# Rebalancing of start-up and early-tile work between the Pool, Vector and Sync engines in the fused attention and MoE kernel

A Trainium2 kernel in raw Bass, reviewed for correctness before it was run.

## The reference

~~~python
import numpy as np
import jax
import jax.numpy as jnp
def _softmax(x, axis=-1):
    return jax.nn.softmax(x, axis=axis)
def _gelu(x):
    return jax.nn.gelu(x, approximate=True)
def _silu(x):
    return jax.nn.silu(x)
def _sigmoid(x):
    return jax.nn.sigmoid(x)
def _layernorm(x, axis=-1, eps=1e-05):
    m = jnp.mean(x, axis=axis, keepdims=True)
    v = jnp.var(x, axis=axis, keepdims=True)
    return (x - m) / jnp.sqrt(v + eps)
def _scatter_add(tgt, idx, src, axis=0):
    return tgt.at[idx].add(src)
def _segment_sum(src, seg, n):
    return jax.ops.segment_sum(src, seg, n)
kernel_name = 'mk_xattn_ffn_d1_seqx_r4_0aba3b'
def setup_inputs(seed: int=0):
    np.random.seed(seed)
    _w = jnp.asarray
    def _rec_inputs():
        import jax
        import jax.numpy as jnp
        _rk = jax.random.key(seed)
        x = -0.000125 + 0.9999 * jax.random.normal(jax.random.fold_in(_rk, 1), (32, 128, 256), jnp.float32)
        _lenS = 128 - jax.random.randint(jax.random.fold_in(_rk, 7), (32,), 0, max(1, 128 // 4) + 1, jnp.int32)
        _lenS2 = 128 - jax.random.randint(jax.random.fold_in(_rk, 8), (32,), 0, max(1, 128 // 4) + 1, jnp.int32)
        _ctx_1024P = jax.random.normal(jax.random.fold_in(_rk, 11), (32, 16, 256), jnp.float32)
        _ctx_1024c = jax.random.dirichlet(jax.random.fold_in(_rk, 511), 0.3 * jnp.ones((16,), jnp.float32), (32, 128))
        _ctx_1024t = jnp.einsum('bsk,bkd->bsd', _ctx_1024c, _ctx_1024P)
        _ctx_1024t = _ctx_1024t * jax.lax.rsqrt(jnp.mean(jnp.square(_ctx_1024t)) + 1e-12) * 0.953939
        ctx_1024 = -1.52775e-05 + 0.999936 * (_ctx_1024t + 0.3 * jax.random.normal(jax.random.fold_in(_rk, 611), (32, 128, 256), jnp.float32))
        return (x, ctx_1024)
    x, ctx_1024 = _rec_inputs()
    def _L0_xattn_setup():
        import jax, jax.numpy as jnp
        import numpy as np
        NUM_HEADS = 16
        key = jax.random.key(seed)
        ks = jax.random.split(key, 11)
        B, S, DIN, DOUT = (8, 1024, 256, 256)
        def xavier(k, shape):
            fan_in, fan_out = (shape[1], shape[0])
            limit = float(np.sqrt(6.0 / (fan_in + fan_out)))
            return jax.random.uniform(k, shape, jnp.float32, -limit, limit)
        return {'q': jax.random.normal(ks[0], (B, S, DIN), jnp.float32), 'k': jax.random.normal(ks[1], (B, S, DIN), jnp.float32), 'v': jax.random.normal(ks[2], (B, S, DIN), jnp.float32), 'Wq': xavier(ks[3], (DOUT, DIN)), 'bq': jnp.zeros((DOUT,), jnp.float32), 'Wk': xavier(ks[4], (DOUT, DIN)), 'bk': jnp.zeros((DOUT,), jnp.float32), 'Wv': xavier(ks[5], (DOUT, DIN)), 'bv': jnp.zeros((DOUT,), jnp.float32), 'Wd': xavier(ks[6], (DOUT, DOUT)), 'bd': jnp.zeros((DOUT,), jnp.float32)}
    _L0_xattn_all = _L0_xattn_setup()
    _L0_xattn_in = {k: v for k, v in _L0_xattn_all.items() if k in ('Wq', 'bq', 'Wk', 'bk', 'Wv', 'bv', 'Wd', 'bd')}
    del _L0_xattn_all
    def _L0_ffn_setup():
        import jax, jax.numpy as jnp
        import numpy as np
        B, T, E, C, H, G = (2, 512, 8, 256, 512, 16)
        key = jax.random.key(seed)
        ks = jax.random.split(key, 7)
        return {'hidden_states': jax.random.normal(ks[0], (B, T, C), jnp.float32), 'w_red': jax.random.normal(ks[1], (C, G), jnp.float32) * 0.02, 'wg': jax.random.normal(ks[2], (E, G), jnp.float32), 'W1': jax.random.normal(ks[3], (E, C, H), jnp.float32) * 0.02, 'b1': jax.random.normal(ks[4], (E, H), jnp.float32) * 0.02, 'W2': jax.random.normal(ks[5], (E, H, C), jnp.float32) * 0.02, 'b2': jax.random.normal(ks[6], (E, C), jnp.float32) * 0.02}
    _L0_ffn_all = _L0_ffn_setup()
    _L0_ffn_in = {k: v for k, v in _L0_ffn_all.items() if k in ('w_red', 'wg', 'W1', 'b1', 'W2', 'b2')}
    del _L0_ffn_all
    return {'x': x, 'ctx_1024': ctx_1024, 'L0_xattn_Wq': _L0_xattn_in['Wq'], 'L0_xattn_bq': _L0_xattn_in['bq'], 'L0_xattn_Wk': _L0_xattn_in['Wk'], 'L0_xattn_bk': _L0_xattn_in['bk'], 'L0_xattn_Wv': _L0_xattn_in['Wv'], 'L0_xattn_bv': _L0_xattn_in['bv'], 'L0_xattn_Wd': _L0_xattn_in['Wd'], 'L0_xattn_bd': _L0_xattn_in['bd'], 'L0_ffn_w_red': _L0_ffn_in['w_red'], 'L0_ffn_wg': _L0_ffn_in['wg'], 'L0_ffn_W1': _L0_ffn_in['W1'], 'L0_ffn_b1': _L0_ffn_in['b1'], 'L0_ffn_W2': _L0_ffn_in['W2'], 'L0_ffn_b2': _L0_ffn_in['b2']}
def reference(x, ctx_1024, L0_xattn_Wq, L0_xattn_bq, L0_xattn_Wk, L0_xattn_bk, L0_xattn_Wv, L0_xattn_bv, L0_xattn_Wd, L0_xattn_bd, L0_ffn_w_red, L0_ffn_wg, L0_ffn_W1, L0_ffn_b1, L0_ffn_W2, L0_ffn_b2):
    import jax
    import jax.numpy as jnp
    def _L0_xattn_ref(q, k, v, Wq, bq, Wk, bk, Wv, bv, Wd, bd):
        import jax, jax.numpy as jnp
        import numpy as np
        NUM_HEADS = 16
        B = q.shape[0]
        H = NUM_HEADS
        O = Wq.shape[0]
        D = O // H
        query = q @ Wq.T + bq
        key_p = k @ Wk.T + bk
        value = v @ Wv.T + bv
        query = query.reshape(B, -1, H, D)
        key_p = key_p.reshape(B, -1, H, D)
        value = value.reshape(B, -1, H, D)
        logits = jnp.einsum('bsid,bsjd->bsij', query, key_p) / jnp.sqrt(jnp.float32(D))
        attn = jax.nn.softmax(logits, axis=-1)
        out = jnp.einsum('bsij,bsjd->bsid', attn, value)
        out = jnp.transpose(out, (0, 2, 1, 3)).reshape(B, -1, O)
        return out @ Wd.T + bd
    def _L0_ffn_ref(hidden_states, w_red, wg, W1, b1, W2, b2):
        import jax, jax.numpy as jnp
        import numpy as np
        B, T, E, C, H, G = (2, 512, 8, 256, 512, 16)
        b, t, c = hidden_states.shape
        x = hidden_states.reshape(-1, c)
        x_red = x @ w_red
        wg_n = wg / jnp.maximum(jnp.linalg.norm(wg, axis=1, keepdims=True), 0.0001)
        logits = x_red @ wg_n.T
        gates = jax.nn.softmax(logits, axis=1)
        scores = jnp.max(gates, axis=1)
        idx = jnp.argmax(gates, axis=1)
        h = jnp.einsum('nc,ech->neh', x, W1) + b1[None]
        h = jnp.take_along_axis(h, idx[:, None, None], axis=1)[:, 0, :]
        h = jax.nn.gelu(h, approximate=False)
        o = jnp.einsum('nh,ehc->nec', h, W2) + b2[None]
        o = jnp.take_along_axis(o, idx[:, None, None], axis=1)[:, 0, :]
        o = o * scores[:, None]
        return o.reshape(b, t, c)
    x = x + _L0_xattn_ref(_layernorm(x, axis=-1), ctx_1024, ctx_1024, L0_xattn_Wq, L0_xattn_bq, L0_xattn_Wk, L0_xattn_bk, L0_xattn_Wv, L0_xattn_bv, L0_xattn_Wd, L0_xattn_bd)
    x = x + _L0_ffn_ref(_layernorm(x, axis=-1), L0_ffn_w_red, L0_ffn_wg, L0_ffn_W1, L0_ffn_b1, L0_ffn_W2, L0_ffn_b2)
    return x
_drawn_inputs = setup_inputs
def setup_inputs(seed=0):
    import zlib
    import numpy as np
    out = dict(_drawn_inputs(seed))
    spreads = {'L0_xattn_bq': (0.0, 0.1),
     'L0_xattn_bk': (0.0, 0.283),
     'L0_xattn_bv': (0.0, 0.1),
     'L0_xattn_bd': (0.0, 0.1)}
    factors = {'L0_ffn_w_red': 4.191,
     'L0_ffn_wg': 4.185,
     'L0_ffn_W1': 4.169,
     'L0_ffn_b1': 8.0,
     'L0_ffn_W2': 4.045,
     'L0_ffn_b2': 8.0}
    for name, (base, spread) in spreads.items():
        noise = np.random.default_rng([zlib.crc32(name.encode()), seed]).standard_normal(out[name].shape)
        drawn = base * np.exp(spread * noise) if base else spread * noise
        out[name] = jnp.asarray(drawn.astype(out[name].dtype))
    for name, factor in factors.items():
        out[name] = (out[name] * factor).astype(out[name].dtype)
    return out
~~~

## The kernel before

This version passed the check below.

Parts that the change does not touch are left out, as marked.

~~~python
import concourse.bass as bass
from concourse import mybir
from contextlib import ExitStack
P = 128
C = 256
NH = 16
HD = C // NH
NT = 32
NTOK = NT * P
NE = 8
HID = 512
NG = 16
KC = C // P
KH = HID // P
NS = NT + NE - 1
NSP = NS + 1
ROW = 2 * C + 4
BW = 4 * C
EPS = 1e-5
HALF = NH // 2
W1W = KC * HID + KH
PVH = [(0, 5), (5, 9), (9, 13), (13, 16)]
FOLD = (2, 0, 0, 0)
PVD, PVG = range(len(PVH) - 1), len(PVH) - 1
class Tile:
    def __init__(self, unroll, i, c):
        self.unroll, self.i, self.c, self.par = unroll, i, c, c % 2
    def at(self, k=0):
        return self.c + k if self.i is None else self.i * self.unroll + (self.c + k)
    def slot(self, ring):
        return self.c % ring
    def turn(self, k=0, ring=2):
        n = self.c // ring + k
        return n if self.i is None else self.i * (self.unroll // ring) + n
def build(nc, x, ctx_in, Wq, bq, Wk, bk, Wv, bv, Wd, bd, w_red, wg, W1, b1, W2, b2, out):
    f32, bf16, i32 = mybir.dt.float32, mybir.dt.bfloat16, mybir.dt.int32
    ALU, ACT, AX = mybir.AluOpType, mybir.ActivationFunctionType, mybir.AxisListType.X
    attn_scr = nc.dram_tensor("attn_scr", [NT, NH, P, HD], f32, kind="Internal").ap()
    row_scr = nc.dram_tensor("row_scr", [NTOK, ROW], f32, kind="Internal").ap()
    bias_scr = nc.dram_tensor("bias_scr", [3, BW], bf16, kind="Internal").ap()
    NB = BW
    es = ExitStack()
    with es:
        def sb(name, shape, dt=f32):
            return es.enter_context(nc.sbuf_tensor(name, shape, dt))
        sems = {}
        def sem(name):
            if name not in sems:
                sems[name] = es.enter_context(nc.semaphore(name))
            return sems[name]
        w1b = sb("w1b", [P, NE, W1W])
        b2b = sb("b2b", [P, NE * C])
        w1f = w1b[:, :, :].rearrange("p e n -> p (e n)")
        w2 = sb("w2", [P, NE * KH * C])
        wT = sb("wT", [P, KC, 4 * C])
        brow = sb("brow", [P, NB], bf16)
        ones = sb("ones", [P, P], bf16)
        ident = sb("ident", [P, P])
        gate = sb("gate", [P, KC, NE])
        w1s = [sb(f"w1s{k}", [P, W1W]) for k in range(2)]
        half = sb("half", [P, 1])
        half8 = sb("half8", [P, NE])
        tri = sb("tri", [P, P], bf16)
        io_e = sb("io_e", [P, NT, NE])
        io_m = sb("io_m", [P, NE, NT])
        io_r = sb("io_r", [P, P, NT // 2], bf16)
        io_k = sb("io_k", [P, NSP, NT // 2], bf16)
        io_n = sb("io_n", [P, NT], bf16)
        pid = sb("pid", [P, 1])
        seg = sb("seg", [P, NE, NT])
        one8 = sb("one8", [P, NE])
        xt = [sb(f"xt{k}", [P, C]) for k in range(2)]
        ct = [sb(f"ct{k}", [P, C]) for k in range(2)]
        xr = [sb(f"xr{k}", [P, C]) for k in range(2)]
        ar = [sb(f"ar{k}", [P, C]) for k in range(2)]
        xn = sb("xn", [P, C])
        xcT = sb("xcT", [P, 4, P])
        q = [sb(f"q{k}", [P, C]) for k in range(2)]
        kk = [sb(f"kk{k}", [P, C]) for k in range(2)]
        prod = [sb(f"prod{k}", [P, HALF, C]) for k in range(2)]
        pv = [sb(f"pv{k}", [P, b_ - a_, C]) for k, (a_, b_) in enumerate(PVH)]
        vs = [sb(f"vs{k}", [P, C]) for k in range(2)]
        lg = sb("lg", [P, NH, NH])
        pr = sb("pr", [P, NH, NH])
        mx = sb("mx", [P, NH])
        sm = sb("sm", [P, NH])
        rsm = sb("rsm", [P, NH])
        ao = [sb(f"ao{k}", [P, NH, HD]) for k in range(2)]
        aoT = sb("aoT", [P, KC, P])
        x2T = sb("x2T", [P, KC, P])
        cat = [sb(f"cat{k}", [P, ROW]) for k in range(2)]
# ... lines 92 to 99 left out
        def bank(name):
            return es.enter_context(nc.psum_tensor(name, [P, 512], f32))
# ... lines 102 to 104 left out
        def on_engine(name):
            return programs[name].append
        def done(inst, ev, by=1):
            return inst.then_inc(sem(ev), by)
        def need(eng, ev, n):
            if not isinstance(n, int) or n > 0:
                eng.wait_ge(sem(ev), n)
        wst4 = sb("wst4", [P, 4, KC, C])
        wst = [wst4[:, w, :, :] for w in range(4)]
        NR = NB // P
# ... lines 115 to 118 left out
        wgT = sb("wgT", [NG, NE])
        wgb = sb("wgb", [P, NE * NG])
        wgs = sb("wgs", [P, NE * NG])
        nr2, nrm, nri = (sb(n, [P, NE]) for n in ("nr2", "nrm", "nri"))
        warm = sb("warm", [P, 2])
        b1s = sb("b1s", [NE * KH, P])
        BIASES = ((bq, 0), (bk, C), (bv, 2 * C), (bd, 3 * C))
# ... lines 126 to 129 left out
        def _(eng):
# ... lines 131 to 136 left out
            need(eng, "pad0", 1)
            done(eng.dma_start(wrp[:, :, 0:NG], w_red.rearrange("(a p) g -> p a g", p=P)), "ld_g", 16)
            done(eng.dma_start(wgb[:, :], wg.rearrange("e g -> (e g)").rearrange("(o n) -> o n", o=1)
                               .broadcast_to((P, NE * NG))), "ld_g", 16)
            with nc.allow_non_contiguous_dma("wg transposed, 128 elements"):
                done(eng.dma_start(wgT[:, :], wg.rearrange("e g -> g e")), "ld_g", 16)
            done(eng.dma_start(b1s[:, :], b1.rearrange("e (k p) -> (e k) p", p=P)), "ld_b1", 16)
            need(eng, "brow0", 1)
# ... lines 145 to 148 left out
        @on_engine("scalar")
        def _(eng):
            load_biases(eng, BIASES[2:])
            need(eng, "filled", 1)
            eng.activation(warm[:, 0:1], half[:, :], ACT.Exp)
        @on_engine("gpsimd")
        def _(eng):
            eng.memset(ident[:, :], 0.0)
            eng.memset(half[:, :], -0.5)
            eng.memset(half2[:, :], -0.5)
            eng.memset(eps2[:, :], EPS)
            eng.memset(nm[:, :], 0.0)
            eng.memset(va[:, :], 0.0)
            eng.memset(ve[:, :], 1.0)
            eng.memset(tri[:, :], 0.0)
            done(eng.memset(seg[:, :, :], 1.0), "filled")
            need(eng, "filled", 1)
            done(eng.affine_select(out=ident[:, :], in_=ident[:, :], compare_op=ALU.not_equal, fill=1.0,
                                   base=0, pattern=[[-1, P]], channel_multiplier=1), "ident")
            done(eng.memset(wrp[:, :, :], 0.0), "pad0")
            done(eng.memset(brow[:, :], 0.0), "brow0")
            done(eng.memset(ones[:, :], 1.0), "ones")
        def constants(eng):
            eng.affine_select(out=tri[:, :], in_=tri[:, :], compare_op=ALU.is_gt, fill=-1.0, base=0,
                              pattern=[[1, P]], channel_multiplier=-1)
            eng.memset(seg[:, :, 0:1], 0.0)
            eng.memset(one8[:, :], 1.0)
            for t, pattern, base, per in ((io_e[:, :, :], [[0, NT], [-1, NE]], NE, 0),
                                          (io_m[:, :, :], [[0, NE], [P, NT]], 0, 0),
                                          (io_r[:, :, :], [[1, P], [0, NT // 2]], 0, 0),
                                          (io_k[:, :, :], [[1, NSP], [0, NT // 2]], 0, 0),
                                          (io_n[:, :], [[1, NT]], 0, 0), (pid[:, :], [[0, 1]], 0, 1)):
                eng.iota(t, pattern, base=base, channel_multiplier=per, allow_small_or_imprecise_dtypes=True)
            done(eng.memset(half8[:, :], -0.5), "const")
        def gate_parts(eng):
            need(eng, "ld_g", 48)
            done(eng.tensor_tensor(wgs[:, :], wgb[:, :], wgb[:, :], ALU.mult), "gsq")
            need(eng, "gsq", 1)
            done(eng.tensor_reduce(nr2[:, :], wgs[:, :].rearrange("p (e g) -> p e g", e=NE), AX, ALU.add), "nr2")
            need(eng, "nr2", 1)
            done(eng.tensor_scalar(nrm[:, :], nr2[:, :], 1e-8, None, ALU.max), "nmax")
            need(eng, "wrt", 1)
            done(eng.tensor_copy(wrT[:, :, :], bY[:, 0:C].rearrange("p (a c) -> p a c", a=KC)), "wrTs")
            done(eng.tensor_copy(w1b[:, :, KC * HID:], bY[:, C:C + NE * KH].rearrange("p (e k) -> p e k", e=NE)),
                 "b1T")
        def fold_gate(eng):
            need(eng, "gpow", 1)
            need(eng, "gmm", 1)
            done(eng.tensor_tensor(gate[:, :, :], bG[:, 0:KC * NE].rearrange("p (a e) -> p a e", a=KC),
                                   nri[:, :].unsqueeze(1).broadcast_to((P, KC, NE)), ALU.mult), "gate")
            for k in range(2):
                done(eng.memset(cat[k][:, 2 * C:ROW], 0.0), "cat0")
        @on_engine("vector")
        def _(eng):
            need(eng, "ld_b", 16 * len(BIASES))
            done(eng.tensor_copy(bsp[:, 0, :], bst[:, :]), "bpart")
            need(eng, "bpart", 1)
            done(eng.tensor_tensor(bres[:, :], bst[:, :], bsp[:, 0, :], ALU.subtract), "bpart")
            need(eng, "bpart", 2)
            done(eng.tensor_copy(bsp[:, 1, :], bres[:, :]), "bpart")
            need(eng, "bpart", 3)
            done(eng.tensor_tensor(bres2[:, :], bres[:, :], bsp[:, 1, :], ALU.subtract), "bpart")
            need(eng, "bpart", 4)
            done(eng.tensor_copy(bsp[:, 2, :], bres2[:, :]), "bsplit")
            for w in range(4):
                need(eng, "wtr", w + 1)
                done(eng.tensor_copy(wT[:, :, w * C:(w + 1) * C],
                                     wbank[w][:, :].rearrange("p (a c) -> p a c", a=KC)), "wT")
        wbank = (bO, bKV[0], bKV[1], bA)
        def gate_transposes(eng):
            need(eng, "ld_g", 48)
            for a in range(KC):
                eng.transpose(bY[:, a * P:(a + 1) * P], wrp[:, a, :], ident[:, :])
            need(eng, "ld_b1", 16)
            done(eng.transpose(bY[:, C:C + NE * KH], b1s[:, :], ident[0:NE * KH, 0:NE * KH]), "wrt")
        def gate_products(eng):
            need(eng, "wrTs", 1)
            for a in range(KC):
                i_ = eng.matmul(bG[:, a * NE:(a + 1) * NE], wrT[0:NG, a, :], wgT[:, :], start=True, stop=True)
            done(i_, "gmm")
        @on_engine("tensor")
        def _(eng):
            need(eng, "ident", 1)
            for w in range(4):
                need(eng, f"ld_w{w}", 16)
                for a in range(KC):
                    for c in range(KC):
                        i_ = eng.transpose(wbank[w][:, c * C + a * P:c * C + (a + 1) * P],
                                           wst[w][:, a, c * P:(c + 1) * P], ident[:, :])
                done(i_, "wtr")
            need(eng, "wT", 4)
        LAGS, FIRST = 6, 8
        def steps(eng, body, total, first, lags, unroll=2, lead=0):
            def step(i, c):
                def on(lag):
                    n = Tile(unroll, i, c - lag)
                    return n if i is not None or 0 <= c - lag < total else None
                body(on)
            last = first + (total - lead - first) // unroll * unroll
            for c in range(first):
                step(None, c)
            with eng.Fori(0, (last - first) // unroll) as i:
                for u in range(unroll):
                    step(i, first + u)
            for c in range(last, total + lags):
                step(None, c)
        @on_engine("sync")
        def _(eng):
            def experts(e):
                done(eng.dma_start(w1b[:, e, 0:KC * HID].rearrange("p (k h) -> p k h", k=KC),
                                   W1[e].rearrange("(k p) h -> p k h", p=P)), "ld_moe", 16)
                done(eng.dma_start(w2[:, e * KH * C:(e + 1) * KH * C].rearrange("p (k c) -> p k c", k=KH),
                                   W2[e].rearrange("(k p) c -> p k c", p=P)), "ld_moe", 16)
            def body(on):
                nxt, a, e, c, g = on(-1), on(0), on(3), on(4), on(6)
                if g:
                    need(eng, "score", g.at(1))
                    done(eng.dma_start(row_scr[bass.ds(g.at() * P, P), :], cat[g.par][:, :]),
                         f"st_r{g.par}", 16)
                if nxt:
                    need(eng, "xn", nxt.at(-1))
                    done(eng.dma_start(xt[nxt.par][:, :], x[nxt.at()]), f"ld_x{nxt.par}", 16)
                    need(eng, "tr_c", nxt.at(-1))
                    done(eng.dma_start(ct[nxt.par][:, :], ctx_in[nxt.at()]), f"ld_c{nxt.par}", 16)
                if c:
                    need(eng, "x2", c.at(-1))
                    done(eng.dma_start(xr[c.par][:, :], x[c.at()]), f"ld_xr{c.par}", 16)
                if e:
                    need(eng, "onorm", e.at(1))
                    done(eng.dma_start(attn_scr[e.at()].rearrange("i t d -> t i d"), ao[e.par][:, :, :]),
                         f"st_a{e.par}", 16)
                    need(eng, f"st_a{e.par}", e.turn(1) * 16)
                    need(eng, "tr_a", e.at(-1))
                    done(eng.dma_start(ar[e.par][:, :], attn_scr[e.at()]
                                       .rearrange("i (a b) d -> (i a) (b d)", b=NH)), f"ld_a{e.par}", 16)
                if a and a.i is None and 2 * a.c < NE:
                    experts(2 * a.c)
                    experts(2 * a.c + 1)
                    if a.c == 0:
                        done(eng.dma_start(b2b[:, :], b2.rearrange("e c -> (e c)")
                                           .rearrange("(o n) -> o n", o=1).broadcast_to((P, NE * C))), "ld_moe", 16)
            steps(eng, body, NT, FIRST, LAGS, lead=1)
            for k in range(2):
                need(eng, f"st_r{k}", NT // 2 * 16)
        def products(eng, n, h):
            if h == 0 or (n.i is None and n.c == 0):
                need(eng, "kcp", n.at(1))
            need(eng, f"qkred{h}", n.at(0))
            done(eng.tensor_tensor(
                prod[h][:, :, :].rearrange("p i (j d) -> p i j d", j=NH),
                q[n.par][:, h * HALF * HD:(h + 1) * HALF * HD].rearrange("p (i d) -> p i d", d=HD)
                .unsqueeze(2).broadcast_to((P, HALF, NH, HD)),
                kk[n.par][:, :].rearrange("p (j d) -> p j d", d=HD)
                .unsqueeze(1).broadcast_to((P, HALF, NH, HD)), ALU.mult), f"qk{h}")
        def on_dve(n):
            return n.i is None and n.c == 0
        ORDER = (1, 0, PVG, 2)
        def pv_mult(eng, b, g):
            lo, hi = PVH[g]
            need(eng, f"pvm{g}", b.at(0))
            done(eng.tensor_tensor(
                pv[g][:, :, :].rearrange("p j (i d) -> p j i d", i=NH),
                vs[b.par][:, lo * HD:hi * HD].rearrange("p (j d) -> p j d", d=HD)
                .unsqueeze(2).broadcast_to((P, hi - lo, NH, HD)),
                pr[:, :, lo:hi].rearrange("p i j -> p j i")
                .unsqueeze(3).broadcast_to((P, hi - lo, NH, HD)), ALU.mult),
                f"pvx{g}" if FOLD[g] else f"pv{g}")
        @on_engine("gpsimd")
        def _(eng):
            def body(on):
                a, d = on(0), on(5)
                if a or d:
                    turn = a.at(1) if a else d.at(6)
                    if a:
                        need(eng, "ve0", a.at(1))
                        need(eng, "xn", a.at(0))
                    if d:
                        need(eng, "ve1", d.at(1))
                        need(eng, "x2n", d.at(0))
                    done(eng.tensor_tensor(rs[:, :], ve[:, :], half2[:, :], ALU.pow), "rs")
                if a and a.i is None and a.c == 0:
                    constants(eng)
                v, b = on(1), on(2)
                if v:
                    products(eng, v, 0)
                    if v.i is None and v.c == 1:
                        need(eng, "nmax", 1)
                        need(eng, "const", 1)
                        done(eng.tensor_tensor(nri[:, :], nrm[:, :], half8[:, :], ALU.pow), "gpow")
                if b:
                    need(eng, "vcp", b.at(1))
                    need(eng, "exp", b.at(1))
                    pv_mult(eng, b, PVG)
                if v and not on_dve(v):
                    products(eng, v, 1)
            steps(eng, body, NT, FIRST, LAGS)
        @on_engine("vector")
        def _(eng):
            def body(on):
                a, v, b, e, c, d, g = (on(k) for k in range(LAGS + 1))
                def fold(n, g):
                    k, m = FOLD[g], PVH[g][1] - PVH[g][0]
                    need(eng, f"pvx{g}", n.at(1))
                    done(eng.tensor_tensor(pv[g][:, 0:k, :], pv[g][:, 0:k, :], pv[g][:, m - k:m, :], ALU.add),
                         f"pv{g}")
                def qk_sum(h):
                    need(eng, f"qk{h}", b.at(1))
                    done(eng.tensor_reduce(lg[:, h * HALF:(h + 1) * HALF, :],
                                           prod[h][:, :, :].rearrange("p i (j d) -> p i j d", j=NH),
                                           AX, ALU.add), f"qkred{h}")
                if v and on_dve(v):
                    products(eng, v, 1)
                    gate_parts(eng)
                if b:
                    qk_sum(0)
                    qk_sum(1)
                if g:
                    need(eng, "gexp", g.at(1))
                    done(eng.reciprocal(cat[g.par][:, 2 * C:2 * C + 1], gs[:, :]), "score")
                if b:
                    need(eng, "qkred1", b.at(1))
                    done(eng.tensor_reduce(mx[:, :], lg[:, :, :], AX, ALU.max), "mx")
                if e:
                    need(eng, "sm", e.at(1))
                    need(eng, "onorm", e.at(0))
                    done(eng.reciprocal(rsm[:, :], sm[:, :]), "rsm")
                if b:
                    need(eng, "mx", b.at(1))
                    done(eng.tensor_tensor(lg[:, :, :], lg[:, :, :],
                                           mx[:, :].unsqueeze(2).broadcast_to((P, NH, NH)),
                                           ALU.subtract), "lsub")
                if e:
                    need(eng, f"pvm{ORDER[-1]}", e.at(1))
                    need(eng, f"st_a{e.par}", e.turn(0) * 16)
                    need(eng, "rsm", e.at(1))
                    done(eng.tensor_tensor(ao[e.par][:, :, :], bO[:, 0:C].rearrange("p (i d) -> p i d", i=NH),
                                           rsm[:, :].unsqueeze(2).broadcast_to((P, NH, HD)), ALU.mult), "onorm")
                if b:
                    need(eng, "vcp", b.at(1))
                    need(eng, "exp", b.at(1))
                    pv_mult(eng, b, 1)
                    need(eng, "rsm", b.at(0))
                    done(eng.tensor_reduce(sm[:, :], pr[:, :, :], AX, ALU.add), "sm")
                    pv_mult(eng, b, 0)
                if c:
                    need(eng, f"ld_xr{c.par}", c.turn(1) * 16)
                    need(eng, "wd", c.at(1))
                    need(eng, f"st_r{c.par}", c.turn(0) * 16)
                    done(eng.tensor_tensor(cat[c.par][:, C:2 * C], bY[:, 0:C], xr[c.par][:, :], ALU.add), "x2")
                if b:
                    fold(b, 0)
                if d:
                    need(eng, "glg", d.at(1))
                    done(eng.tensor_reduce(gm[:, :], bG[:, C:C + NE], AX, ALU.max), "gm")
                if b:
                    pv_mult(eng, b, 2)
                if d:
                    need(eng, "gm", d.at(1))
                    done(eng.tensor_scalar(glog[:, d.at(), :], bG[:, C:C + NE], gm[:, :], None,
                                           ALU.subtract), "gsub")
                if a and a.i is None and a.c == 4:
                    fold_gate(eng)
            steps(eng, body, NT, FIRST, LAGS)
        @on_engine("scalar")
        def _(eng):
# ... lines 414 to 434 left out
            def body(on):
                a, v, b, c, d, g = (on(k) for k in (0, 1, 2, 4, 5, 6))
                if a and (a.i is not None or a.c == 0 or a.c >= FIRST):
                    front(a)
                if g:
# ... lines 440 to 451 left out
                if v:
                    need(eng, "kv", v.at(1))
                    need(eng, f"pv{PVD[-1]}", v.at(-1))
                    need(eng, f"pv{PVG}", v.at(-1))
                    done(eng.activation(vs[v.par][:, :], bKV[v.par][:, C:2 * C], ACT.Copy), "vcp")
                if c:
# ... lines 458 to 466 left out
                if b:
                    need(eng, "lsub", b.at(1))
                    need(eng, f"pv{PVD[-1]}", b.at(0))
                    need(eng, f"pv{PVG}", b.at(0))
                    done(eng.activation(pr[:, :, :], lg[:, :, :], ACT.Exp, scale=HD ** -0.5), "exp")
                if a:
                    need(eng, "tr_in", a.at(1))
                    need(eng, "kv", a.at(0))
                    done(eng.activation(xcT[:, :, :], bT[:, :].rearrange("p (a c) -> p a c", a=4),
                                        ACT.Copy), "xcT")
                    if a.i is None and a.c + 1 < FIRST:
                        front(Tile(a.unroll, None, a.c + 1))
                if a:
                    need(eng, "qq", a.at(1))
# ... lines 481 to 484 left out
                if c:
                    need(eng, "x2", c.at(1))
                    moments(c, 1, cat[c.par][:, C:2 * C])
            steps(eng, body, NT, FIRST, LAGS)
            eng.activation(warm[:, 1:2], half[:, :], ACT.Gelu)
        @on_engine("tensor")
        def _(eng):
            def bias(dst, off, n):
                return eng.matmul(dst, ones[:, :], brow[:, off:off + n], start=True, stop=False)
            def body(on):
                a, b, c, d = (on(k) for k in (0, 2, 4, 5))
                def pv_sum(g):
                    need(eng, f"pv{g}", b.at(1))
                    heads = PVH[g][1] - PVH[g][0] - FOLD[g]
                    for j in range(heads):
                        i_ = eng.matmul(bO[:, 0:C], ident[:, :], pv[g][:, j, :],
                                        start=(g == ORDER[0] and j == 0), stop=(g == ORDER[-1] and j == heads - 1))
                    done(i_, f"pvm{g}")
                if c:
# ... lines 504 to 516 left out
                if d:
                    need(eng, "x2n", d.at(1))
                    need(eng, "gsub", d.at(0))
                    if d.i is None and d.c == 0:
                        need(eng, "gate", 1)
                    for k in range(KC):
# ... lines 523 to 530 left out
                if c:
                    need(eng, "x2", c.at(0))
                    if c.i is None and c.c == 0:
                        need(eng, "b1T", 1)
                    bias(bY[:, 0:C], 3 * C, C)
                if a:
                    need(eng, "qcp", a.at(0))
                    if a.i is None and a.c == 0:
                        need(eng, "ld_br", 16)
                        need(eng, "ones", 1)
# ... lines 541 to 556 left out
                if a:
# ... lines 558 to 564 left out
                    done(i_, "kv")
                    if a.i is None and a.c == 0:
                        gate_transposes(eng)
                    if a.i is None and a.c == 1:
                        gate_products(eng)
                if b:
                    need(eng, "onorm", b.at(0))
                    for g in ORDER:
                        pv_sum(g)
            steps(eng, body, NT, FIRST, LAGS)
        def fl(t):
            return t[:, :, :].rearrange("p a b -> p (a b)")
        r0, r1 = fl(prod[0]), fl(prod[1])
        oh = sb("oh", [P, NT, NE], bf16)
        idg = sb("idg", [P, NSP], i32)
        ids = sb("ids", [P, NSP], i32)
        texp = sb("texp", [P, NSP], i32)
        key = r0[:, 1024:1280].rearrange("p (n e) -> p n e", e=NE)
        top = r0[:, 1280:1280 + NT]
# ... lines 584 to 592 left out
        posr = r1[:, 800:832].bitcast(bf16)[:, 0:NT]
        posk = r1[:, 832:864].bitcast(bf16)[:, 0:NT]
        pint = r1[:, 864:896].bitcast(i32)
        pir = r1[:, 896:928].bitcast(i32)
        pik = r1[:, 928:960].bitcast(i32)
        tcmp = r1[:, 960:960 + NSP * NE].rearrange("p (k e) -> p k e", e=NE)
        tsum = r1[:, 1280:1280 + NSP]
        tmin = r1[:, 1320:1320 + NSP]
        inv = r1[:, 1360:1360 + NSP]
        emp = r1[:, 1400:1400 + NSP]
        inv2 = r1[:, 1440:1440 + NSP]
        selr = [pv[k][:, 0:4, :].rearrange("p a b -> p (a b)").bitcast(bf16)
                .rearrange("p (r n) -> p r n", r=P) for k in range(2)]
        selk = [t.bitcast(bf16)[:, 0:16 * 3 * NSP].rearrange("p (w k n) -> p w k n", w=3, k=NSP)
                for t in (fl(pv[2]), w1s[0][:, 0:KC * HID])]
        @on_engine("vector")
        def _(eng):
            steps_ = [0]
            def then(i_):
                steps_[0] += 1
                done(i_, "rv")
                need(eng, "rv", steps_[0])
            need(eng, "const", 1)
            need(eng, "gsub", NT)
            then(eng.scalar_tensor_tensor(key, glog[:, :, :], 0.0, io_e[:, :, :], ALU.is_ge, ALU.mult))
            then(eng.tensor_reduce(top, key, AX, ALU.max))
            done(eng.tensor_tensor(oh[:, :, :], key, top.unsqueeze(2).broadcast_to((P, NT, NE)),
                                   ALU.is_equal), "oh")
            need(eng, "cnt", 1)
            then(eng.tensor_tensor_scan(inc.rearrange("p e n -> p (e n)"), seg[:, :, :].rearrange("p e n -> p (e n)"),
                                        bT[:, 0:NT * NE], 0.0, ALU.mult, ALU.add))
            then(eng.tensor_tensor(gtm, inc[:, :, NT - 1:NT].broadcast_to((P, NE, NT)), io_m[:, :, :], ALU.is_gt))
            then(eng.tensor_reduce(til, gtm, AX, ALU.add))
            then(eng.tensor_tensor_scan(tinc, one8[:, :], til, 0.0, ALU.mult, ALU.add))
            then(eng.tensor_tensor(texc, tinc, til, ALU.subtract))
            then(eng.scalar_tensor_tensor(exc, texc.unsqueeze(2).broadcast_to((P, NE, NT)), float(P), inc,
                                          ALU.mult, ALU.add))
            then(eng.tensor_tensor(slot, bQ[:, 0:NT * NE].rearrange("p (e n) -> p e n", e=NE), exc, ALU.add))
            then(eng.tensor_tensor(slot, slot, ohe, ALU.mult))
            then(eng.tensor_reduce(pos, slot.rearrange("p e n -> p n e"), AX, ALU.add))
            then(eng.tensor_copy(pint, pos))
            then(eng.tensor_scalar(pir, pint, P - 1, None, ALU.bitwise_and))
            then(eng.tensor_scalar(pik, pint, P.bit_length() - 1, None, ALU.logical_shift_right))
            then(eng.tensor_copy(posr, pir))
            then(eng.tensor_copy(posk, pik))
            NH2 = NT // 2
            for k in range(2):
                n = slice(k * NH2, (k + 1) * NH2)
                done(eng.tensor_tensor(selr[k], io_r[:, :, :], posr[:, n].unsqueeze(1).broadcast_to((P, P, NH2)),
                                       ALU.is_equal), "selr")
                then(eng.tensor_tensor(selk[k][:, 0, :, :], io_k[:, :, :],
                                       posk[:, n].unsqueeze(1).broadcast_to((P, NSP, NH2)), ALU.is_equal))
                done(eng.tensor_scalar(selk[k][:, 1, :, :], selk[k][:, 0, :, :], pid[:, :], None, ALU.mult), "selp")
                done(eng.tensor_tensor(selk[k][:, 2, :, :], selk[k][:, 0, :, :],
                                       io_n[:, n].unsqueeze(1).broadcast_to((P, NSP, NH2)), ALU.mult), "selk")
            then(eng.tensor_tensor(tcmp, tinc.unsqueeze(1).broadcast_to((P, NSP, NE)),
                                   io_k[:, :, 0:1].broadcast_to((P, NSP, NE)), ALU.is_le))
            then(eng.tensor_reduce(tsum, tcmp, AX, ALU.add))
            then(eng.tensor_scalar(tmin, tsum, float(NE - 1), None, ALU.min))
            done(eng.tensor_copy(texp[:, :], tmin), "texp")
            need(eng, "invmm", 1)
            then(eng.tensor_copy(inv2, bO[:, NSP:2 * NSP]))
            done(eng.scalar_tensor_tensor(idg[:, :], bO[:, 2 * NSP:3 * NSP], float(P), inv2, ALU.mult, ALU.add), "idg")
            then(eng.scalar_tensor_tensor(inv, bO[:, 2 * NSP:3 * NSP], float(P), inv2, ALU.mult, ALU.add))
            then(eng.tensor_scalar(emp, bO[:, 0:NSP], -float(NTOK), float(NTOK), ALU.mult, ALU.add))
            done(eng.tensor_tensor(ids[:, :], emp, inv, ALU.add), "ids")
        @on_engine("tensor")
        def _(eng):
            need(eng, "oh", 1)
            need(eng, "const", 1)
            need(eng, "xcT", NT)
            need(eng, "qcp", NT)
            need(eng, "onorm", NT)
            eng.matmul(bQ[:, 0:NT * NE], tri[:, :], ohe, start=True, stop=True)
            done(eng.matmul(bT[:, 0:NT * NE], ones[:, :], ohe, start=True, stop=True), "cnt")
            for n in range(NT):
                k = n // 16
                if n % 16 == 0:
                    need(eng, "selk", k + 1)
                i_ = eng.matmul(bO[:, 0:3 * NSP], selr[k][:, :, n % 16],
                                selk[k][:, :, :, n % 16].rearrange("p w k -> p (w k)"),
                                start=(n == 0), stop=(n == NT - 1))
            done(i_, "invmm")
        RB, FIRSTB, LAGSB = 4, 8, 4
# ... lines 677 to 684 left out
        WARM = 11
        bH, bX, bYB = bKV, [bT, bQ], [bY, bG]
        @on_engine("gpsimd")
        def _(eng):
            def hold(k):
                eng.tensor_tensor(held[:, k:k + 1], half[:, :], half[:, :], ALU.add)
            need(eng, "idg", 1)
            for k in range(2):
                need(eng, f"st_r{k}", NT // 2 * 16)
            def body(on):
# ... lines 695 to 699 left out
                if c:
                    if c.i is None and c.c == 0:
                        need(eng, "ids", 1)
                    k, at = c.slot(RB), eng.snap(c.at())
                    need(eng, f"sca{k}", c.turn(0, RB) * 16)
                    done(eng.tensor_copy(isc[k][:, :], ids[:, bass.ds(at, 1)]), "isc")
                if a:
# ... lines 707 to 709 left out
                    hold(0)
                    done(eng.indirect_dma_start(gr[k][:, :], None, row_scr,
                                                bass.IndirectOffsetOnAxis(ap=ig[k][:, :], axis=0)),
                         f"gat{k}", 16)
                if c:
# ... lines 715 to 718 left out
                    done(eng.indirect_dma_start(out, bass.IndirectOffsetOnAxis(ap=isc[k][:, :], axis=0),
                                                yo[k][:, :], None, bounds_check=NTOK - 1,
                                                oob_is_err=False), f"sca{k}", 16)
            steps(eng, body, NS, FIRSTB, LAGSB, RB)
# ... lines 723 to 725 left out
        def _(eng):
# ... lines 727 to 730 left out
            for _ in range(WARM):
                eng.matmul(bA[:, :], ones[:, :], brow[:, 0:2 * C], start=True, stop=True)
            def body(on):
                x_, a, b = on(1), on(2), on(3)
# ... lines 735 to 775 left out
        def _(eng):
            need(eng, "texp", 1)
            need(eng, "ld_moe", 16 * (2 * NE + 1))
            def body(on):
                x_, b = on(1), on(3)
                if x_:
                    ex = eng.value_load(texp[0:1, bass.ds(x_.at(), 1)], min_val=0, max_val=NE - 1)
                    need(eng, "gel", x_.at(-1))
                    done(eng.tensor_scalar(w1s[x_.par][:, :], w1f[:, bass.ds(ex * W1W, W1W)], 1.0, None,
                                           ALU.mult), "w1s")
                    need(eng, "gtr", x_.at(1))
                    need(eng, "up", x_.at(-1))
                    done(eng.tensor_copy(gT[x_.par][:, :, :],
                                         bX[x_.par][:, 0:C].rearrange("p (a c) -> p a c", a=KC)), "gT")
                if b:
# ... lines 791 to 793 left out
                    done(eng.tensor_tensor(yb[b.par][:, :], bYB[b.par][:, 0:C], b2b[:, bass.ds(eb * C, C)],
                                           ALU.add), "yb")
                    need(eng, "yb", b.at(1))
                    need(eng, f"sca{k}", b.turn(0, RB) * 16)
                    done(eng.scalar_tensor_tensor(yo[k][:, :], yb[b.par][:, :], gr[k][:, 2 * C:2 * C + 1],
                                                  gr[k][:, C:2 * C], ALU.mult, ALU.add), "yo")
            steps(eng, body, NS, FIRSTB, LAGSB, RB)
        block = es.enter_context(nc.Block())
# ... lines 802 to 805 left out
_INS = ["x", "ctx_1024", "L0_xattn_Wq", "L0_xattn_bq", "L0_xattn_Wk", "L0_xattn_bk", "L0_xattn_Wv",
        "L0_xattn_bv", "L0_xattn_Wd", "L0_xattn_bd", "L0_ffn_w_red", "L0_ffn_wg", "L0_ffn_W1",
        "L0_ffn_b1", "L0_ffn_W2", "L0_ffn_b2"]
def kernel(**inputs):
# ... lines 810 to 814 left out
    for name in _INS:
        a = np.ascontiguousarray(inputs[name])
        arrays[f"in_{name}"] = a
        args.append(nc.dram_tensor(f"in_{name}", a.shape, mybir.dt.from_np(a.dtype), kind="ExternalInput").ap())
    out = nc.dram_tensor("out", [NTOK, C], mybir.dt.float32, kind="ExternalOutput").ap()
    build(nc, *args, out)
    r = run_bass_kernel_spmd(nc, [arrays], core_ids=[0])
    return r.results[0]["out"].reshape(NT, P, C)
~~~

## The change

The change shortens the ramp of the attention pipeline. Pool writes two narrow iotas, which Vector widens to bf16 before its loop. The gate-norm arithmetic moves into Vector's preamble, with the `pow` right behind Pool's constants. The expert weight loads are spread over steps 1 to 7 instead of crowding the first four. Vector also takes the second half of the QK products for one more early tile, and Pool issues its QK products ahead of its PV share, with the PV accumulation order changed to match.

~~~diff
--- before.py
+++ after.py
@@ -64,8 +64,10 @@
         io_e = sb("io_e", [P, NT, NE])
         io_m = sb("io_m", [P, NE, NT])
         io_r = sb("io_r", [P, P, NT // 2], bf16)
         io_k = sb("io_k", [P, NSP, NT // 2], bf16)
+        io_r1 = sb("io_r1", [P, P])
+        io_k1 = sb("io_k1", [P, NSP])
         io_n = sb("io_n", [P, NT], bf16)
         pid = sb("pid", [P, 1])
         seg = sb("seg", [P, NE, NT])
         one8 = sb("one8", [P, NE])
@@ -168,26 +170,24 @@
             done(eng.memset(wrp[:, :, :], 0.0), "pad0")
             done(eng.memset(brow[:, :], 0.0), "brow0")
             done(eng.memset(ones[:, :], 1.0), "ones")
         def constants(eng):
+            for t, n in ((io_r1, P), (io_k1, NSP)):
+                i_ = eng.iota(t[:, :], [[1, n]], base=0, channel_multiplier=0, allow_small_or_imprecise_dtypes=True)
+            done(i_, "iotas")
             eng.affine_select(out=tri[:, :], in_=tri[:, :], compare_op=ALU.is_gt, fill=-1.0, base=0,
                               pattern=[[1, P]], channel_multiplier=-1)
             eng.memset(seg[:, :, 0:1], 0.0)
             eng.memset(one8[:, :], 1.0)
             for t, pattern, base, per in ((io_e[:, :, :], [[0, NT], [-1, NE]], NE, 0),
                                           (io_m[:, :, :], [[0, NE], [P, NT]], 0, 0),
-                                          (io_r[:, :, :], [[1, P], [0, NT // 2]], 0, 0),
-                                          (io_k[:, :, :], [[1, NSP], [0, NT // 2]], 0, 0),
                                           (io_n[:, :], [[1, NT]], 0, 0), (pid[:, :], [[0, 1]], 0, 1)):
                 eng.iota(t, pattern, base=base, channel_multiplier=per, allow_small_or_imprecise_dtypes=True)
             done(eng.memset(half8[:, :], -0.5), "const")
+            need(eng, "const", 1)
+            need(eng, "nmax", 1)
+            done(eng.tensor_tensor(nri[:, :], nrm[:, :], half8[:, :], ALU.pow), "gpow")
         def gate_parts(eng):
-            need(eng, "ld_g", 48)
-            done(eng.tensor_tensor(wgs[:, :], wgb[:, :], wgb[:, :], ALU.mult), "gsq")
-            need(eng, "gsq", 1)
-            done(eng.tensor_reduce(nr2[:, :], wgs[:, :].rearrange("p (e g) -> p e g", e=NE), AX, ALU.add), "nr2")
-            need(eng, "nr2", 1)
-            done(eng.tensor_scalar(nrm[:, :], nr2[:, :], 1e-8, None, ALU.max), "nmax")
             need(eng, "wrt", 1)
             done(eng.tensor_copy(wrT[:, :, :], bY[:, 0:C].rearrange("p (a c) -> p a c", a=KC)), "wrTs")
             done(eng.tensor_copy(w1b[:, :, KC * HID:], bY[:, C:C + NE * KH].rearrange("p (e k) -> p e k", e=NE)),
                  "b1T")
@@ -213,8 +213,17 @@
             for w in range(4):
                 need(eng, "wtr", w + 1)
                 done(eng.tensor_copy(wT[:, :, w * C:(w + 1) * C],
                                      wbank[w][:, :].rearrange("p (a c) -> p a c", a=KC)), "wT")
+            need(eng, "ld_g", 48)
+            done(eng.tensor_tensor(wgs[:, :], wgb[:, :], wgb[:, :], ALU.mult), "gsq")
+            need(eng, "gsq", 1)
+            done(eng.tensor_reduce(nr2[:, :], wgs[:, :].rearrange("p (e g) -> p e g", e=NE), AX, ALU.add), "nr2")
+            need(eng, "nr2", 1)
+            done(eng.tensor_scalar(nrm[:, :], nr2[:, :], 1e-8, None, ALU.max), "nmax")
+            need(eng, "iotas", 1)
+            for wide, row, n in ((io_r, io_r1, P), (io_k, io_k1, NSP)):
+                done(eng.tensor_copy(wide[:, :, :], row[:, :].unsqueeze(2).broadcast_to((P, n, NT // 2))), "wide")
         wbank = (bO, bKV[0], bKV[1], bA)
         def gate_transposes(eng):
             need(eng, "ld_g", 48)
             for a in range(KC):
@@ -280,19 +289,19 @@
                     need(eng, f"st_a{e.par}", e.turn(1) * 16)
                     need(eng, "tr_a", e.at(-1))
                     done(eng.dma_start(ar[e.par][:, :], attn_scr[e.at()]
                                        .rearrange("i (a b) d -> (i a) (b d)", b=NH)), f"ld_a{e.par}", 16)
-                if a and a.i is None and 2 * a.c < NE:
-                    experts(2 * a.c)
-                    experts(2 * a.c + 1)
-                    if a.c == 0:
+                if a and a.i is None and 1 <= a.c < FIRST:
+                    for n in range(a.c - 1, NE if a.c == FIRST - 1 else a.c):
+                        experts(n)
+                    if a.c == FIRST - 1:
                         done(eng.dma_start(b2b[:, :], b2.rearrange("e c -> (e c)")
                                            .rearrange("(o n) -> o n", o=1).broadcast_to((P, NE * C))), "ld_moe", 16)
             steps(eng, body, NT, FIRST, LAGS, lead=1)
             for k in range(2):
                 need(eng, f"st_r{k}", NT // 2 * 16)
         def products(eng, n, h):
-            if h == 0 or (n.i is None and n.c == 0):
+            if h == 0 or on_dve(n):
                 need(eng, "kcp", n.at(1))
             need(eng, f"qkred{h}", n.at(0))
             done(eng.tensor_tensor(
                 prod[h][:, :, :].rearrange("p i (j d) -> p i j d", j=NH),
@@ -300,10 +309,10 @@
                 .unsqueeze(2).broadcast_to((P, HALF, NH, HD)),
                 kk[n.par][:, :].rearrange("p (j d) -> p j d", d=HD)
                 .unsqueeze(1).broadcast_to((P, HALF, NH, HD)), ALU.mult), f"qk{h}")
         def on_dve(n):
-            return n.i is None and n.c == 0
-        ORDER = (1, 0, PVG, 2)
+            return n.i is None and n.c in (0, 2)
+        ORDER = (1, 0, 2, PVG)
         def pv_mult(eng, b, g):
             lo, hi = PVH[g]
             need(eng, f"pvm{g}", b.at(0))
             done(eng.tensor_tensor(
@@ -330,18 +339,14 @@
                     constants(eng)
                 v, b = on(1), on(2)
                 if v:
                     products(eng, v, 0)
-                    if v.i is None and v.c == 1:
-                        need(eng, "nmax", 1)
-                        need(eng, "const", 1)
-                        done(eng.tensor_tensor(nri[:, :], nrm[:, :], half8[:, :], ALU.pow), "gpow")
+                if v and not on_dve(v):
+                    products(eng, v, 1)
                 if b:
                     need(eng, "vcp", b.at(1))
                     need(eng, "exp", b.at(1))
                     pv_mult(eng, b, PVG)
-                if v and not on_dve(v):
-                    products(eng, v, 1)
             steps(eng, body, NT, FIRST, LAGS)
         @on_engine("vector")
         def _(eng):
             def body(on):
@@ -357,9 +362,10 @@
                                            prod[h][:, :, :].rearrange("p i (j d) -> p i j d", j=NH),
                                            AX, ALU.add), f"qkred{h}")
                 if v and on_dve(v):
                     products(eng, v, 1)
-                    gate_parts(eng)
+                    if v.c == 0:
+                        gate_parts(eng)
                 if b:
                     qk_sum(0)
                     qk_sum(1)
                 if g:
@@ -612,8 +618,9 @@
                 steps_[0] += 1
                 done(i_, "rv")
                 need(eng, "rv", steps_[0])
             need(eng, "const", 1)
+            need(eng, "wide", 2)
             need(eng, "gsub", NT)
             then(eng.scalar_tensor_tensor(key, glog[:, :, :], 0.0, io_e[:, :, :], ALU.is_ge, ALU.mult))
             then(eng.tensor_reduce(top, key, AX, ALU.max))
             done(eng.tensor_tensor(oh[:, :, :], key, top.unsqueeze(2).broadcast_to((P, NT, NE)),
~~~

## The check

The check is the build for the chip, then a run in the instruction-level simulator with its race detector on. The run must end, and the outputs must be finite and agree with the reference within bounds. The ways it can end:

A. it passes
B. a data race: two accesses to the same memory (SBUF, PSUM or DRAM) that nothing orders, a PSUM bank conflict among them
C. a semaphore race: a wait that different increments can meet, or an increment or clear that is not ordered with a wait and can change what the wait sees
D. deadlock or hang: instructions wait on each other for ever, whether the build finds the cycle, the simulator stops, or the run times out
E. NaN or inf turns up in an output or on the way
F. wrong values: finite, but they differ from the reference by more than the check allows
G. a read of memory that was never written or still holds another tile's data, or an access out of bounds
H. the build refuses the kernel: no space, an operand or instruction that the hardware rules do not allow, or a check of the builder such as low-precision accumulation
I. the chip stops the program with an error

## The review, before the run

**Vector's QK products for tile 2 (least trust).** `on_dve` now accepts `n.c in (0, 2)`. In the Vector body, `a, v, b, ...` are `on(0), on(1), on(2), ...`, so step c handles v = tile c-1 and b = tile c-2. The code order within a step is `if v and on_dve(v): products(eng, v, 1)`, and only then `if b: qk_sum(0); qk_sum(1)`.

`products` guards the reuse of `prod[h]` with `need(eng, f"qkred{h}", n.at(0))`. There is one `prod[1]` for all tiles, since the list is indexed by head half and not by tile parity. The only visible increment of `qkred1` is the one in `qk_sum(1)`, once per tile, on Vector.

- Step 1: v = tile 0 and `n.at(0)` = 0, so `need` emits no wait. This is the only case the previous version had.
- Step 2: v = tile 1 is on Pool. b = tile 0, and `qk_sum(1)` brings `qkred1` to 1.
- Step 3: v = tile 2 is on Vector, and `products` waits for `qkred1 >= 2`. The second increment is tile 1's `qk_sum(1)`, which is in the same step on the same engine, after this wait.

Vector's stream is in order, so it waits for an instruction behind its own wait. No other engine supplies the increment. Pool then stops in its step 3 on `qkred0 >= 2`, and Scalar, Tensor and Sync follow as `mx`, `lsub` and `onorm` stop. The guard itself is right: without it, tile 2's products would overwrite tile 1's `prod[1]` before its reduction. The fault is the order.

**`qk1` with two producers.** Vector increments it for tiles 0 and 2, Pool for the others. Up to the stall, tile 0 and then tile 1 are ordered as before.

**Narrow iotas and widening.** `done(i_, "iotas")` sits on the second of two Pool iotas, the same last-instruction pattern that `const` uses. Values up to 127 and 39 are exact in bf16. `wide` rises by two and the routing code waits for 2. The shapes [P, 128, 16] and [P, 40, 16] match the broadcasts.

**Preamble cycle between Pool and Vector.** Pool signals `iotas` before it waits for `nmax`. Vector signals `nmax` before it waits for `iotas`. There is no cycle here. `ld_g` reaches 48 from DMAs that do not depend on either.

**Gate power.** `half8` is ordered by `need(eng, "const", 1)` and `nrm` by `nmax`. `fold_gate` still waits for `gpow` and `gmm`.

**Expert loads.** Steps 1 to 6 load experts 0 to 5, and step 7 loads 6, 7 and `b2b`. The count is 17 DMAs, or 272, which equals `16 * (2 * NE + 1)`. The tail steps fail `a.c < FIRST`, so nothing loads twice. The `b1T` copy writes columns of `w1b` disjoint from the expert DMAs.

**PV order.** The start flag stays on group 1 and the stop flag moves to `PVG`. `onorm` waits for `pvm{ORDER[-1]}`, now `pvm3`, which comes last on Tensor. Each group's buffer still has its own `pvm{g}` guard. The head counts 3, 4, 4, 3 match the fold.

**Pool reorder.** `products(v, 1)` before `pv_mult(b, PVG)` needs `qkred1 >= v.at(0)`. That is the reduction of the preceding tile, which Vector runs early in the same step before any wait on this step's PV work. It is safe.

**Space.** The new tiles add 672 bytes per partition. A rough tally of the visible and likely tiles is about 195 KB, against the 208 KiB that the Trainium skill's SBUF page gives as usable.

Chances: A 2%, B 1%, C 1%, D 94%, E 0.3%, F 0.7%, G 0.3%, H 0.5%, I 0.2%.

Forecast: D

## The result

The version deadlocked.

~~~text
DeadlockException: Deadlock detected!
simulate(): machine quiescent with 28 timeline(s) still parked — deadlock:
  core 0 I-2050: parked on SemWait { wait: SyncWait { sync_type: semaphore, id: 174, ant_name: Some("lsub"), wait_mode: sem_ge_imm, wait_value: Some(2), wait_reg: None }, receive_overhead_ns: 4 }
  core 0 I-2731: parked on DeviceAcquire { device: Engine { engine: PE, component: WAIT_STAGE }, role: OTHER, parts: DeviceParts { mask: 65535, mode: 0 } }
  core 0 I-2731: parked on SemWait { wait: SyncWait { sync_type: semaphore, id: 212, ant_name: Some("xcT"), wait_mode: sem_ge_imm, wait_value: Some(4), wait_reg: None }, receive_overhead_ns: 29 }
  core 0 I-2732: parked on DeviceAcquire { device: Engine { engine: PE, component: WAIT_STAGE }, role: OTHER, parts: DeviceParts { mask: 65535, mode: 0 } }
  core 0 I-2733: parked on DeviceAcquire { device: Engine { engine: PE, component: WAIT_STAGE }, role: OTHER, parts: DeviceParts { mask: 65535, mode: 0 } }
  core 0 I-2734: parked on DeviceAcquire { device: Engine { engine: PE, component: WAIT_STAGE }, role: OTHER, parts: DeviceParts { mask: 65535, mode: 0 } }
  core 0 I-2736: parked on DeviceAcquire { device: Engine { engine: PE, component: WAIT_STAGE }, role: OTHER, parts: DeviceParts { mask: 65535, mode: 0 } }
  core 0 I-358: parked on SemWait { wait: SyncWait { sync_type: semaphore, id: 142, ant_name: Some("qkred0"), wait_mode: sem_ge_imm, wait_value: Some(2), wait_reg: None }, receive_overhead_ns: 35 }
  core 0 I-361: parked on DeviceAcquire { device: Engine { engine: Pool, component: WAIT_STAGE }, role: OTHER, parts: DeviceParts { mask: 65535, mode: 0 } }
  core 0 I-852: parked on SemWait { wait: SyncWait { sync_type: semaphore, id: 143, ant_name: Some("qkred1"), wait_mode: sem_ge_imm, wait_value: Some(2), wait_reg: None }, receive_overhead_ns: 7 }
  core 0 I-854: parked on DeviceAcquire { device: Engine { engine: DVE, component: WAIT_STAGE }, role: OTHER, parts: DeviceParts { mask: 65535, mode: 0 } }
  core 0 I-856: parked on DeviceAcquire { device: Engine { engine: DVE, component: WAIT_STAGE }, role: OTHER, parts: DeviceParts { mask: 65535, mode: 0 } }
  core 0 I-858: parked on DeviceAcquire { device: Engine { engine: DVE, component: WAIT_STAGE }, role: OTHER, parts: DeviceParts { mask: 65535, mode: 0 } }
  core 0 I-860: parked on DeviceAcquire { device: Engine { engine: DVE, component: WAIT_STAGE }, role: OTHER, parts: DeviceParts { mask: 65535, mode: 0 } }
  core 0 I-862: parked on DeviceAcquire { device: Engine { engine: DVE, component: WAIT_STAGE }, role: OTHER, parts: DeviceParts { mask: 65535, mode: 0 } }
[cut]
~~~

## The repair

A later version passed the same check. Against the failing version:

~~~diff
--- before.py
+++ after.py
@@ -241,18 +241,19 @@
             for w in range(4):
                 need(eng, f"ld_w{w}", 16)
                 for a in range(KC):
                     for c in range(KC):
                         i_ = eng.transpose(wbank[w][:, c * C + a * P:c * C + (a + 1) * P],
                                            wst[w][:, a, c * P:(c + 1) * P], ident[:, :])
                 done(i_, "wtr")
             need(eng, "wT", 4)
         LAGS, FIRST = 6, 8
+        EXPERTS_IN = {0: (), 1: (0, 1), 2: (2, 3), 3: (4,), 4: (5,), 5: (6,), 6: (7,), 7: ()}
         def steps(eng, body, total, first, lags, unroll=2, lead=0):
             def step(i, c):
                 def on(lag):
                     n = Tile(unroll, i, c - lag)
                     return n if i is not None or 0 <= c - lag < total else None
                 body(on)
             last = first + (total - lead - first) // unroll * unroll
             for c in range(first):
                 step(None, c)
@@ -284,39 +285,39 @@
                     done(eng.dma_start(xr[c.par][:, :], x[c.at()]), f"ld_xr{c.par}", 16)
                 if e:
                     need(eng, "onorm", e.at(1))
                     done(eng.dma_start(attn_scr[e.at()].rearrange("i t d -> t i d"), ao[e.par][:, :, :]),
                          f"st_a{e.par}", 16)
                     need(eng, f"st_a{e.par}", e.turn(1) * 16)
                     need(eng, "tr_a", e.at(-1))
                     done(eng.dma_start(ar[e.par][:, :], attn_scr[e.at()]
                                        .rearrange("i (a b) d -> (i a) (b d)", b=NH)), f"ld_a{e.par}", 16)
-                if a and a.i is None and 1 <= a.c < FIRST:
-                    for n in range(a.c - 1, NE if a.c == FIRST - 1 else a.c):
+                if a and a.i is None and a.c < FIRST:
+                    for n in EXPERTS_IN[a.c]:
                         experts(n)
                     if a.c == FIRST - 1:
                         done(eng.dma_start(b2b[:, :], b2.rearrange("e c -> (e c)")
                                            .rearrange("(o n) -> o n", o=1).broadcast_to((P, NE * C))), "ld_moe", 16)
             steps(eng, body, NT, FIRST, LAGS, lead=1)
             for k in range(2):
                 need(eng, f"st_r{k}", NT // 2 * 16)
         def products(eng, n, h):
-            if h == 0 or on_dve(n):
+            if h == 0 or (n.i is None and n.c == 0):
                 need(eng, "kcp", n.at(1))
             need(eng, f"qkred{h}", n.at(0))
             done(eng.tensor_tensor(
                 prod[h][:, :, :].rearrange("p i (j d) -> p i j d", j=NH),
                 q[n.par][:, h * HALF * HD:(h + 1) * HALF * HD].rearrange("p (i d) -> p i d", d=HD)
                 .unsqueeze(2).broadcast_to((P, HALF, NH, HD)),
                 kk[n.par][:, :].rearrange("p (j d) -> p j d", d=HD)
                 .unsqueeze(1).broadcast_to((P, HALF, NH, HD)), ALU.mult), f"qk{h}")
         def on_dve(n):
-            return n.i is None and n.c in (0, 2)
+            return n.i is None and n.c == 0
         ORDER = (1, 0, 2, PVG)
         def pv_mult(eng, b, g):
             lo, hi = PVH[g]
             need(eng, f"pvm{g}", b.at(0))
             done(eng.tensor_tensor(
                 pv[g][:, :, :].rearrange("p j (i d) -> p j i d", i=NH),
                 vs[b.par][:, lo * HD:hi * HD].rearrange("p (j d) -> p j d", d=HD)
                 .unsqueeze(2).broadcast_to((P, hi - lo, NH, HD)),
                 pr[:, :, lo:hi].rearrange("p i j -> p j i")
@@ -357,20 +358,19 @@
                     done(eng.tensor_tensor(pv[g][:, 0:k, :], pv[g][:, 0:k, :], pv[g][:, m - k:m, :], ALU.add),
                          f"pv{g}")
                 def qk_sum(h):
                     need(eng, f"qk{h}", b.at(1))
                     done(eng.tensor_reduce(lg[:, h * HALF:(h + 1) * HALF, :],
                                            prod[h][:, :, :].rearrange("p i (j d) -> p i j d", j=NH),
                                            AX, ALU.add), f"qkred{h}")
                 if v and on_dve(v):
                     products(eng, v, 1)
-                    if v.c == 0:
-                        gate_parts(eng)
+                    gate_parts(eng)
                 if b:
                     qk_sum(0)
                     qk_sum(1)
                 if g:
                     need(eng, "gexp", g.at(1))
                     done(eng.reciprocal(cat[g.par][:, 2 * C:2 * C + 1], gs[:, :]), "score")
                 if b:
                     need(eng, "qkred1", b.at(1))
                     done(eng.tensor_reduce(mx[:, :], lg[:, :, :], AX, ALU.max), "mx")
~~~

## Which parts matter

Each of these was run through the same check:

- only the part of the repair at lines 250 to 250 (from `def steps(eng, body, total, first, lags, unroll=2, lead=0):`) of the failing version: deadlocked, as before
- only the part of the repair at lines 303 to 303 (from `if h == 0 or on_dve(n):`) of the failing version: deadlocked, as before
- only the part of the repair at lines 313 to 313 (from `return n.i is None and n.c in (0, 2)`) of the failing version: passed the check
- only the part of the repair at lines 366 to 367 (from `if v.c == 0:`) of the failing version: deadlocked, as before

## Why

**The fault.** `return n.i is None and n.c in (0, 2)` puts tile 2's second half of the QK products on Vector. In Vector's body that call comes first, under `if v and on_dve(v):`. The reductions `qk_sum(0)` and `qk_sum(1)` come after it.

**The count.** `steps` calls `step(None, c)` for the first eight steps, and `on(lag)` gives tile c - lag. At step 3, v = `on(1)` is tile 2 and b = `on(2)` is tile 1. Vector's code order in that step is:

1. `products(eng, v, 1)` for tile 2, which emits `need(eng, f"qkred{h}", n.at(0))`, that is `qkred1 >= 2`.
2. `qk_sum(0)` and `qk_sum(1)` for tile 1, which raise `qkred0` and `qkred1` from 1 to 2.

The waiter stands before the holder in one in-order stream, and no other shown code increments `qkred1`. Vector therefore waits for its own later instruction. Tile 0 never showed this, because `n.at(0)` is 0 there and `need` emits no wait.

**The message.** I-852 is parked on `qkred1` with `wait_value: Some(2)`, and I-854 to I-862 are parked at the DVE wait stage. The wait before `mx` for tile 1 also asks for `qkred1 >= 2`. It can be excluded: `qk_sum(0)` for tile 1 comes before it in Vector's code, yet I-358 is still parked on `qkred0` at 2, with a Pool instruction at the wait stage.

The other engines follow:

- Pool's `products(eng, v, 0)` for tile 2 needs `qkred0 >= 2`, which sits behind Vector's stalled wait.
- Scalar's `exp` for tile 1 needs `lsub >= 2`, also behind it (I-2050).
- Scalar's `xcT` for tile 3, the fourth, comes after that `exp` in Scalar's code. I-2731 is parked on `xcT` at 4, with PE instructions at the wait stage. The Tensor line that emits this wait is left out.

**The repair.** The runs of parts decide. Restoring `return n.i is None and n.c == 0` (line 313) alone passed. Pool then makes tile 2's products, and its wait on `qkred1` no longer stands in front of Vector's reduction. Vector's `qk_sum` calls for tile 1 wait for `qk0` and `qk1` at 2, and Pool makes the second increment of each in its step 2. The cycle is gone and the guard on `prod[1]` stays, so this is a cure. It gives up Vector's share of tile 2.

The other parts do not bear on it:

- Line 303 drops the `kcp` wait for tile 2 on Vector and leaves the `qkred1` wait in place. It deadlocked alone. With line 313 restored, both forms mean the same.
- Lines 366 to 367 decide whether `gate_parts` runs again after tile 2's `products`, the stalled call. They deadlocked alone.
- The `EXPERTS_IN` table at line 250 deadlocked alone. The passing run kept the failing version's expert loop, so the new load schedule is not needed.

That run also kept the widened iotas, the moved gate arithmetic, the new `ORDER` and Pool's new issue order, so none of them fails this check.

**Not settled.** Calling `products` for tile 2 after the two `qk_sum` calls would remove this self-wait and keep the offload (not run). Whether the rest of the kernel is ordered for that, notably the reuse of `q` and `kk` on Scalar, lies partly in lines left out. The tool's list is cut, so Sync's position is not shown.

## On a chip

It would hang on a chip too. The Trainium skill's TensorE page ("TensorE: Matmul & The Clock Gate") gives Vector's queue as strict FIFO, so the increment behind the wait can never run, and its page "Debugging Trainium Hangs" lists unsatisfiable semaphore waits as a cause of hangs at kernel level. No chip run is shown.

## The review in hindsight

The review was right in the letter and in the cause. The deciding step was to write out step 3 of Vector's body with tile numbers and to ask where the increment stands: "The second increment is tile 1's `qk_sum(1)`, which is in the same step on the same engine, after this wait." It also saw why tile 0 had been harmless, since `n.at(0)` is 0 and no wait is emitted. It named Pool's stall on `qkred0 >= 2`, which the tool shows.

One sentence is only partly shown by the message. "Scalar, Tensor and Sync follow as `mx`, `lsub` and `onorm` stop" fits Scalar, which is parked on `lsub`. The PE entry is on `xcT` at 4, held up because Scalar's `xcT` copy comes after its `exp`. Sync does not appear in the part of the message shown.

Its findings of no fault for the iotas, the gate arithmetic, the expert loads, the PV order and Pool's reorder are borne out by the run that restored only line 313.

## What to carry to other kernels

When work moves from one engine to another, list its waits again and find which engine makes each increment. A wait that was harmless across two engines becomes a self-deadlock if the increment it needs comes later in the new engine's own stream and nothing else supplies it. A special case proven only for tile 0 proves little, because its count is zero and its wait is not emitted. Work out the first trip where the count is positive, in the code order of the receiving engine.
